# The DRAM exchange of transposed probability blocks: its quadrant writes split over two issuing queues, with some deferred to the next iteration

A Trainium2 kernel in Tile, reviewed for correctness before it was run.

## The reference

~~~python
import numpy as np
import jax
import jax.numpy as jnp
def _softmax(x, axis=-1):
    return jax.nn.softmax(x, axis=axis)
def _gelu(x):
    return jax.nn.gelu(x, approximate=True)
def _silu(x):
    return jax.nn.silu(x)
def _sigmoid(x):
    return jax.nn.sigmoid(x)
def _layernorm(x, axis=-1, eps=1e-05):
    m = jnp.mean(x, axis=axis, keepdims=True)
    v = jnp.var(x, axis=axis, keepdims=True)
    return (x - m) / jnp.sqrt(v + eps)
def _scatter_add(tgt, idx, src, axis=0):
    return tgt.at[idx].add(src)
def _segment_sum(src, seg, n):
    return jax.ops.segment_sum(src, seg, n)
kernel_name = 'mk_adaln_ffn_d2_seqx_r8_d34ab4'
def setup_inputs(seed: int=0):
    np.random.seed(seed)
    _w = jnp.asarray
    def _rec_inputs():
        import jax
        import jax.numpy as jnp
        _rk = jax.random.key(seed)
        x = -0.000125 + 0.9999 * jax.random.normal(jax.random.fold_in(_rk, 1), (8, 128, 512), jnp.float32)
        _lenS = 128 - jax.random.randint(jax.random.fold_in(_rk, 7), (8,), 0, max(1, 128 // 4) + 1, jnp.int32)
        _lenS2 = 128 - jax.random.randint(jax.random.fold_in(_rk, 8), (8,), 0, max(1, 128 // 4) + 1, jnp.int32)
        itok_B_3_7 = jax.random.randint(jax.random.fold_in(_rk, 11), (8,), 3, 8, jnp.int32)
        itok_Bx16_0_63 = jax.random.randint(jax.random.fold_in(_rk, 12), (8, 16), 0, 64, jnp.int32)
        itok_B_207_1644 = jax.random.randint(jax.random.fold_in(_rk, 13), (8,), 207, 1645, jnp.int32)
        return (x, itok_B_3_7, itok_Bx16_0_63, itok_B_207_1644)
    x, itok_B_3_7, itok_Bx16_0_63, itok_B_207_1644 = _rec_inputs()
    def _L0_cond_setup():
        import jax, jax.numpy as jnp
        import numpy as np
        MAX_LORAS, OUT, IN = (8, 512, 512)
        B, S = (4, 256)
        key = jax.random.key(seed)
        k1, k2, k3 = jax.random.split(key, 3)
        x = jax.random.normal(k1, (B, S, IN), dtype=jnp.float32)
        weight = jax.random.normal(k2, (MAX_LORAS, OUT, IN), dtype=jnp.float32) * 0.02
        adapter_ids = jax.random.randint(k3, (B,), 0, MAX_LORAS, dtype=jnp.int32)
        return {'x': x, 'weight': weight, 'adapter_ids': adapter_ids}
    _L0_cond_all = _L0_cond_setup()
    _L0_cond_in = {k: v for k, v in _L0_cond_all.items() if k in ('weight',)}
    del _L0_cond_all
    def _L0_ffn_setup():
        import jax, jax.numpy as jnp
        import numpy as np
        B, S, D_IN, D_OUT = (2, 256, 512, 512)
        E, K, R = (8, 2, 16)
        SCALING = 32.0 / 16.0
        key = jax.random.key(seed)
        ks = jax.random.split(key, 6)
        x = jax.random.normal(ks[0], (B, S, D_IN), dtype=jnp.float32)
        gate_w = jax.random.normal(ks[1], (E, D_IN), dtype=jnp.float32) * 0.02
        base_w = jax.random.normal(ks[2], (D_OUT, D_IN), dtype=jnp.float32) * 0.02
        base_b = jax.random.normal(ks[3], (D_OUT,), dtype=jnp.float32) * 0.02
        lora_A = jax.random.normal(ks[4], (E, R, D_IN), dtype=jnp.float32) * 0.02
        lora_B = jax.random.normal(ks[5], (E, D_OUT, R), dtype=jnp.float32) * 0.02
        return {'x': x, 'gate_w': gate_w, 'base_w': base_w, 'base_b': base_b, 'lora_A': lora_A, 'lora_B': lora_B}
    _L0_ffn_all = _L0_ffn_setup()
    _L0_ffn_in = {k: v for k, v in _L0_ffn_all.items() if k in ('gate_w', 'base_w', 'base_b', 'lora_A', 'lora_B')}
    del _L0_ffn_all
    def _L1_cond_setup():
        import jax, jax.numpy as jnp
        import numpy as np
        B, S, HID = (4, 128, 512)
        D, HQ, HK = (128, 32, 8)
        PAGES, PSIZE, NPP = (64, 32, 16)
        THETA = 10000.0
        EPS = 1e-06
        SCALE = 1.0 / float(np.sqrt(D))
        def _rmsnorm(t, w):
            var = jnp.mean(t * t, axis=-1, keepdims=True)
            return t * jax.lax.rsqrt(var + EPS) * w
        def _rope(t, pos):
            inv_freq = 1.0 / THETA ** (jnp.arange(0, D, 2, dtype=jnp.float32) / D)
            freqs = pos[..., None].astype(jnp.float32) * inv_freq
            cos = jnp.cos(freqs)[:, :, None, :]
            sin = jnp.sin(freqs)[:, :, None, :]
            t1, t2 = (t[..., :D // 2], t[..., D // 2:])
            return jnp.concatenate([t1 * cos - t2 * sin, t2 * cos + t1 * sin], axis=-1)
        key = jax.random.key(seed)
        ks = jax.random.split(key, 10)
        x = jax.random.normal(ks[0], (B, S, HID), jnp.float32)
        Wq = jax.random.normal(ks[1], (HQ * D, HID), jnp.float32) * 0.02
        Wk = jax.random.normal(ks[2], (HK * D, HID), jnp.float32) * 0.02
        Wv = jax.random.normal(ks[3], (HK * D, HID), jnp.float32) * 0.02
        Wo = jax.random.normal(ks[4], (HID, HQ * D), jnp.float32) * 0.02
        q_norm_w = jax.random.uniform(ks[5], (D,), jnp.float32)
        k_norm_w = jax.random.uniform(ks[6], (D,), jnp.float32)
        k_cache = jax.random.normal(ks[7], (PAGES, PSIZE, HK, D), jnp.float32)
        v_cache = jax.random.normal(ks[8], (PAGES, PSIZE, HK, D), jnp.float32)
        block_table = jnp.arange(B * NPP, dtype=jnp.int32).reshape(B, NPP)
        cache_seqlens = jax.random.randint(ks[9], (B,), 0, 475).astype(jnp.int32)
        return dict(x=x, Wq=Wq, Wk=Wk, Wv=Wv, Wo=Wo, q_norm_w=q_norm_w, k_norm_w=k_norm_w, k_cache=k_cache, v_cache=v_cache, block_table=block_table, cache_seqlens=cache_seqlens)
    _L1_cond_all = _L1_cond_setup()
    _L1_cond_in = {k: v for k, v in _L1_cond_all.items() if k in ('Wq', 'Wk', 'Wv', 'Wo', 'q_norm_w', 'k_norm_w', 'k_cache', 'v_cache')}
    del _L1_cond_all
    def _L1_ffn_setup():
        import jax, jax.numpy as jnp
        import numpy as np
        IN_F = 512
        OUT_F = 512
        RANK = 8
        NUM_EXPERTS = 64
        TOP_K = 16
        ROUTER_DIM = 16
        ALPHA = 32
        SCALING = ALPHA / TOP_K
        BOTTLENECK = NUM_EXPERTS * RANK
        key = jax.random.key(seed)
        ks = jax.random.split(key, 5)
        x = jax.random.normal(ks[0], (4, 512, IN_F), dtype=jnp.float32)
        bound_a = float(np.sqrt(6.0 / IN_F))
        A_w = jax.random.uniform(ks[1], (BOTTLENECK, IN_F), jnp.float32, -bound_a, bound_a)
        B_w = jax.random.normal(ks[2], (OUT_F, BOTTLENECK), dtype=jnp.float32) * 0.02
        Wq_w = jax.random.normal(ks[3], (ROUTER_DIM, IN_F), dtype=jnp.float32) * 0.02
        keys = jax.random.normal(ks[4], (NUM_EXPERTS, ROUTER_DIM), dtype=jnp.float32) * 0.01
        return {'x': x, 'A_w': A_w, 'B_w': B_w, 'Wq_w': Wq_w, 'keys': keys}
    _L1_ffn_all = _L1_ffn_setup()
    _L1_ffn_in = {k: v for k, v in _L1_ffn_all.items() if k in ('A_w', 'B_w', 'Wq_w', 'keys')}
    del _L1_ffn_all
    return {'x': x, 'itok_B_3_7': itok_B_3_7, 'itok_Bx16_0_63': itok_Bx16_0_63, 'itok_B_207_1644': itok_B_207_1644, 'L0_cond_weight': _L0_cond_in['weight'], 'L0_ffn_gate_w': _L0_ffn_in['gate_w'], 'L0_ffn_base_w': _L0_ffn_in['base_w'], 'L0_ffn_base_b': _L0_ffn_in['base_b'], 'L0_ffn_lora_A': _L0_ffn_in['lora_A'], 'L0_ffn_lora_B': _L0_ffn_in['lora_B'], 'L1_cond_Wq': _L1_cond_in['Wq'], 'L1_cond_Wk': _L1_cond_in['Wk'], 'L1_cond_Wv': _L1_cond_in['Wv'], 'L1_cond_Wo': _L1_cond_in['Wo'], 'L1_cond_q_norm_w': _L1_cond_in['q_norm_w'], 'L1_cond_k_norm_w': _L1_cond_in['k_norm_w'], 'L1_cond_k_cache': _L1_cond_in['k_cache'], 'L1_cond_v_cache': _L1_cond_in['v_cache'], 'L1_ffn_A_w': _L1_ffn_in['A_w'], 'L1_ffn_B_w': _L1_ffn_in['B_w'], 'L1_ffn_Wq_w': _L1_ffn_in['Wq_w'], 'L1_ffn_keys': _L1_ffn_in['keys']}
def reference(x, itok_B_3_7, itok_Bx16_0_63, itok_B_207_1644, L0_cond_weight, L0_ffn_gate_w, L0_ffn_base_w, L0_ffn_base_b, L0_ffn_lora_A, L0_ffn_lora_B, L1_cond_Wq, L1_cond_Wk, L1_cond_Wv, L1_cond_Wo, L1_cond_q_norm_w, L1_cond_k_norm_w, L1_cond_k_cache, L1_cond_v_cache, L1_ffn_A_w, L1_ffn_B_w, L1_ffn_Wq_w, L1_ffn_keys):
    import jax
    import jax.numpy as jnp
    def _L0_cond_ref(x, weight, adapter_ids):
        import jax, jax.numpy as jnp
        import numpy as np
        MAX_LORAS, OUT, IN = (8, 512, 512)
        B, S = (4, 256)
        w = weight[adapter_ids]
        return jnp.einsum('bsi,boi->bso', x, w)
    def _L0_ffn_ref(x, gate_w, base_w, base_b, lora_A, lora_B):
        import jax, jax.numpy as jnp
        import numpy as np
        B, S, D_IN, D_OUT = (2, 256, 512, 512)
        E, K, R = (8, 2, 16)
        SCALING = 32.0 / 16.0
        gate_logits = jnp.einsum('bsd,ed->bse', x, gate_w)
        weights, selected = jax.lax.top_k(gate_logits, K)
        weights = jax.nn.softmax(weights.astype(jnp.float32), axis=2).astype(x.dtype)
        result = jnp.einsum('bsd,od->bso', x, base_w) + base_b
        w_full = jnp.sum(jax.nn.one_hot(selected, E, dtype=x.dtype) * weights[..., None], axis=2)
        low = jnp.einsum('bsd,erd->ebsr', x, lora_A)
        lora_out = jnp.einsum('ebsr,eor,bse->bso', low, lora_B, w_full)
        result = result + SCALING * lora_out
        return result
    def _L1_cond_ref(x, Wq, Wk, Wv, Wo, q_norm_w, k_norm_w, k_cache, v_cache, block_table, cache_seqlens):
        import jax, jax.numpy as jnp
        import numpy as np
        B, S, HID = (4, 128, 512)
        D, HQ, HK = (128, 32, 8)
        PAGES, PSIZE, NPP = (64, 32, 16)
        THETA = 10000.0
        EPS = 1e-06
        SCALE = 1.0 / float(np.sqrt(D))
        def _rmsnorm(t, w):
            var = jnp.mean(t * t, axis=-1, keepdims=True)
            return t * jax.lax.rsqrt(var + EPS) * w
        def _rope(t, pos):
            inv_freq = 1.0 / THETA ** (jnp.arange(0, D, 2, dtype=jnp.float32) / D)
            freqs = pos[..., None].astype(jnp.float32) * inv_freq
            cos = jnp.cos(freqs)[:, :, None, :]
            sin = jnp.sin(freqs)[:, :, None, :]
            t1, t2 = (t[..., :D // 2], t[..., D // 2:])
            return jnp.concatenate([t1 * cos - t2 * sin, t2 * cos + t1 * sin], axis=-1)
        bsz, seqlen, _ = x.shape
        q = jnp.einsum('bsd,ed->bse', x, Wq).reshape(bsz, seqlen, HQ, D)
        k = jnp.einsum('bsd,ed->bse', x, Wk).reshape(bsz, seqlen, HK, D)
        v = jnp.einsum('bsd,ed->bse', x, Wv).reshape(bsz, seqlen, HK, D)
        q = _rmsnorm(q, q_norm_w)
        k = _rmsnorm(k, k_norm_w)
        pos = cache_seqlens[:, None] + jnp.arange(seqlen)[None, :]
        q = _rope(q, pos)
        k = _rope(k, pos)
        L = NPP * PSIZE
        kc = k_cache[block_table].reshape(bsz, L, HK, D)
        vc = v_cache[block_table].reshape(bsz, L, HK, D)
        k_all = jnp.concatenate([kc, k], axis=1)
        v_all = jnp.concatenate([vc, v], axis=1)
        valid_c = jnp.arange(L)[None, :] < cache_seqlens[:, None]
        valid = jnp.concatenate([valid_c, jnp.ones((bsz, seqlen), dtype=bool)], axis=1)
        rep = HQ // HK
        k_all = jnp.repeat(k_all, rep, axis=2)
        v_all = jnp.repeat(v_all, rep, axis=2)
        scores = jnp.einsum('bqhd,bkhd->bhqk', q, k_all) * SCALE
        scores = jnp.where(valid[:, None, None, :], scores, -1e+30)
        probs = jax.nn.softmax(scores, axis=-1)
        o = jnp.einsum('bhqk,bkhd->bqhd', probs, v_all)
        o = o.reshape(bsz, seqlen, HQ * D)
        return jnp.einsum('bse,de->bsd', o, Wo)
    def _L1_ffn_ref(x, A_w, B_w, Wq_w, keys):
        import jax, jax.numpy as jnp
        import numpy as np
        IN_F = 512
        OUT_F = 512
        RANK = 8
        NUM_EXPERTS = 64
        TOP_K = 16
        ROUTER_DIM = 16
        ALPHA = 32
        SCALING = ALPHA / TOP_K
        BOTTLENECK = NUM_EXPERTS * RANK
        q = jnp.einsum('bsd,rd->bsr', x, Wq_w)
        scores = jnp.einsum('bsr,er->bse', q, keys)
        top_vals, top_idx = jax.lax.top_k(scores, TOP_K)
        top_w = jax.nn.softmax(top_vals, axis=-1)
        gate = jnp.sum(jax.nn.one_hot(top_idx, NUM_EXPERTS, dtype=top_w.dtype) * top_w[..., None], axis=-2)
        z = jnp.einsum('bsd,nd->bsn', x, A_w)
        z = z.reshape(*z.shape[:-1], NUM_EXPERTS, RANK)
        z_gated = (z * gate[..., None]).reshape(*z.shape[:-2], BOTTLENECK)
        out = jnp.einsum('bsn,on->bso', z_gated, B_w) * SCALING
        return out
    x = x + _L0_ffn_ref(_L0_cond_ref(x, L0_cond_weight, itok_B_3_7), L0_ffn_gate_w, L0_ffn_base_w, L0_ffn_base_b, L0_ffn_lora_A, L0_ffn_lora_B)
    x = x + _L1_ffn_ref(_L1_cond_ref(x, L1_cond_Wq, L1_cond_Wk, L1_cond_Wv, L1_cond_Wo, L1_cond_q_norm_w, L1_cond_k_norm_w, L1_cond_k_cache, L1_cond_v_cache, itok_Bx16_0_63, itok_B_207_1644), L1_ffn_A_w, L1_ffn_B_w, L1_ffn_Wq_w, L1_ffn_keys)
    return x
_drawn_inputs = setup_inputs
def setup_inputs(seed=0):
    import zlib
    import numpy as np
    out = dict(_drawn_inputs(seed))
    spreads = {}
    factors = {'L0_ffn_gate_w': 2.886,
     'L0_ffn_base_b': 3.072,
     'L1_cond_Wq': 8.0,
     'L1_cond_Wk': 8.0,
     'L1_cond_Wv': 8.0,
     'L1_cond_Wo': 8.0,
     'L1_cond_q_norm_w': 8.0,
     'L1_cond_k_norm_w': 8.0,
     'L1_cond_k_cache': 8.0,
     'L1_cond_v_cache': 8.0,
     'L1_ffn_A_w': 8.0,
     'L1_ffn_B_w': 8.0,
     'L1_ffn_Wq_w': 8.0,
     'L1_ffn_keys': 8.0}
    for name, (base, spread) in spreads.items():
        noise = np.random.default_rng([zlib.crc32(name.encode()), seed]).standard_normal(out[name].shape)
        drawn = base * np.exp(spread * noise) if base else spread * noise
        out[name] = jnp.asarray(drawn.astype(out[name].dtype))
    for name, factor in factors.items():
        out[name] = (out[name] * factor).astype(out[name].dtype)
    return out
~~~

## The kernel before

This version passed the check below.

Parts that the change does not touch are left out, as marked.

~~~python
from contextlib import ExitStack
import concourse.bass as bass
import concourse.tile as tile
from concourse import mybir
from concourse.bass import ds
from concourse.masks import make_identity
from concourse._compat import with_exitstack
F32 = mybir.dt.float32
I32 = mybir.dt.int32
AF = mybir.ActivationFunctionType
ALU = mybir.AluOpType
AX = mybir.AxisListType
PSUM = bass.MemoryType.PSUM
P = 128
B = 8
S = 128
DM = 512
NC = DM // P
E0, K0, R0 = 8, 2, 16
SC0 = 2.0
D = 128
HKV, REP = 8, 4
NH = REP + 1
PAGES, PSIZE, NPP = 64, 32, 16
L = NPP * PSIZE
LC = L // P
NK = L + S
GH = 2
NQ = HKV // GH
HW = NH // 2 * D + D
QD = P // 32
PW = REP * (LC + 1) * 32
XW = PW + NH * 32
EPS = 1e-6
SCALE = D ** -0.5
E1, R1, RD = 64, 8, 16
SC1 = 2.0
WARM = 32
TINY = 2.0 ** -60
EXPONENT = 0x7F800000
BIG = 3.0e38
MASKED = 1.0e30
PI = 3.141592653589793
PI_LOW = 3.1415925
INV_2PI = 0.15915494309189535
ROUND = 12582912.0
# ... lines 47 to 75 left out
):
# ... lines 77 to 88 left out
    const = ctx.enter_context(tc.tile_pool(name="const", bufs=1))
    keep = ctx.enter_context(tc.tile_pool(name="keep", bufs=1))
    wp = ctx.enter_context(tc.tile_pool(name="wp", bufs=1))
    kvp = ctx.enter_context(tc.tile_pool(name="kvp", bufs=2))
    ids = const.tile([1, B], I32, name="ids")
    nc.sync.dma_start(out=ids, in_=lora_ids)
    pg = const.tile([1, B * NPP], I32, name="pg")
    vrow = const.tile([P, NQ, B * LC], I32, name="vrow")
    ident = const.tile([P, P], F32, name="ident")
    make_identity(nc, ident)
    half_pi = const.tile([P, 1], F32, name="half_pi")
    nc.gpsimd.memset(half_pi, PI / 2)
    mhalf = const.tile([P, NH], F32, name="mhalf")
    nc.gpsimd.memset(mhalf, -0.5)
    nw = const.tile([P, 2, D], F32, name="nw")
# ... lines 104 to 107 left out
    kidx = const.tile([P, NK], F32, name="kidx")
    nc.gpsimd.memset(kidx[:, L:], -BIG)
    lenf = const.tile([P, B], F32, name="lenf")
    up = const.tile([P, B], F32, name="up")
    down = const.tile([P, B], F32, name="down")
    eps = const.tile([P, B], F32, name="eps")
    cos = const.tile([P, B, D // 2], F32, name="cos")
    sin = const.tile([P, B, D // 2], F32, name="sin")
    xo = keep.tile([P, B // 2, 7, 2, S], F32, name="xo")
    yp = ctx.enter_context(tc.tile_pool(name="yp", bufs=3))
    dram = ctx.enter_context(tc.tile_pool(name="dram", bufs=1, space=bass.MemoryType.DRAM))
    y_d = [dram.tile([P, DM], F32, name=f"yd_{b}") for b in range(B)]
    x1_d = [dram.tile([P, DM], F32, name=f"x1d_{b}") for b in range(B)]
    ya_t = {}
    def load_y(st):
        t = yp.tile([P, DM], F32, tag="ya", name=f"ya_{st}")
        nc.sync.dma_start(out=t, in_=y_d[st % B])
        ya_t[st] = t
    wq_t, wo_t = {}, {}
# ... lines 127 to 145 left out
    def load_o(g, first=0, end=REP):
        if first == 0:
            wo_t[g] = wp.tile([P, REP, DM], F32, tag="wo", name=f"wo_{g}", bufs=GH + 1)
# ... lines 149 to 152 left out
    def gather(step, first=0, end=NPP):
        hf, b = divmod(step, B)
        if first == 0:
            kv_t[step] = (
                kvp.tile([P, NPP, GH, PSIZE], F32, tag="kt", name=f"kt_{step}"),
                kvp.tile([P, LC, GH * D], F32, tag="vt", name=f"vt_{step}", bufs=3),
            )
        kt, vt = kv_t[step]
        for j in range(first, end):
            at = b * NPP + j
            page = nc.sync.value_load(pg[0:1, at : at + 1])
            nc.sync.dma_start(
                out=kt[:, j, :, :].rearrange("p g t -> p (g t)"),
                in_=kc[hf, ds(page, 1)].rearrange("o p f -> p (o f)"),
            )
    def gather_v(step, first=0, end=LC):
        hf, b = divmod(step, B)
        for c in range(first, end):
            at = b * LC + c
            nc.gpsimd.indirect_dma_start(
                out=kv_t[step][1][:, c, :],
                out_offset=None,
                in_=vc,
                in_offset=bass.IndirectOffsetOnAxis(ap=vrow[:, hf, at : at + 1], axis=0),
            )
    ps_s = ctx.enter_context(tc.tile_pool(name="ps_s", bufs=2, space=PSUM))
    ps_1 = ctx.enter_context(tc.tile_pool(name="ps_1", bufs=1, space=PSUM))
    def bank(tag, name):
        return ps_1.tile([P, DM], F32, tag=tag, name=name)
    def banks(name):
        return ps_s.tile([P, 2 * DM], F32, tag="s", name=name)
    pj = ctx.enter_context(tc.tile_pool(name="pj", bufs=1))
    units = [(st, st // B * GH + j) for st in range(NQ * B) for j in range(GH)]
    NU = len(units)
    rs_t, qk_t, vn_t, tab_t, c_t, part_t = {}, {}, {}, {}, {}, {}
    def make_tables(st):
        b = st % B
        t = pj.tile([P, 2, 4, D // 2], F32, tag="tab", name=f"tab_{st}", bufs=2)
# ... lines 191 to 196 left out
    PRODUCTS = {
# ... lines 198 to 205 left out
    def project(k, j, products):
        pr, g = k % (B // 2), k // (B // 2) * GH + j
        key = k, j
        for i in products:
# ... lines 210 to 217 left out
            if i == 1:
                part_t[key] = pj.tile([P, HW], F32, tag="u", name=f"u_{k}_{j}")
                nc.scalar.copy(part_t[key], ps)
                c_t[4 * k + j] = pj.tile([P, 2 * HW], F32, tag="c0", name=f"c0_{k}_{j}", bufs=2)
                c_t[4 * k + 2 + j] = pj.tile([P, 2 * HW], F32, tag="c1", name=f"c1_{k}_{j}", bufs=2)
# ... lines 223 to 236 left out
    def project_whole(k, j, r, c):
        u = 4 * k + 2 * r + j
        if u not in c_t:
            c_t[u] = pj.tile([P, 2 * HW], F32, tag=f"c{r}", name=f"c{r}_{k}_{j}", bufs=2)
# ... lines 241 to 252 left out
    def norms(u):
        cs, b = c_t[u], units[u][0] % B
        ss = pj.tile([P, NH], F32, tag="ss", name=f"ss_{u}", bufs=5)
        sq = pj.tile([P, D], F32, tag="sq", name=f"sq_{u}")
# ... lines 257 to 259 left out
        vn = pj.tile([P, D], F32, tag="vn", name=f"vn_{u}", bufs=6)
# ... lines 261 to 263 left out
        rs = pj.tile([P, NH], F32, tag="rs", name=f"rs_{u}", bufs=5)
        nc.gpsimd.tensor_tensor(rs, ss, mhalf, ALU.pow)
        rs_t[u] = rs
    def rotate_q(u):
        cs, tab = c_t[u], tab_t[units[u][0]]
        q = cs.rearrange("p (x n) -> p x n", x=2)[:, :, : 2 * D]
        ca = pj.tile([P, NH, 2, D // 2], F32, tag="ca", name=f"ca_{u}")
        sa = pj.tile([P, NH, 2, D // 2], F32, tag="sa", name=f"sa_{u}")
# ... lines 272 to 281 left out
    def rotate_k(u):
        cs, rs, tab = c_t.pop(u), rs_t[u], tab_t[units[u][0]]
        ca, sa = qk_t[u]
        for i, o in enumerate((ca, sa)):
# ... lines 286 to 297 left out
    def transpose_qk(u, home=None):
        qk = qk_t.pop(u)
        t = banks(f"tq_{u}")
        for h in range(NH):
# ... lines 302 to 304 left out
        if home is None:
            home = pj.tile([P, NH * S], F32, tag="qkT", name=f"qkT_{u}", bufs=2)
        nc.scalar.copy(home, t[:, : NH * S])
        qkT_t[u] = home.rearrange("p (h s) -> p h s", h=NH)
    with ExitStack() as l0:
        w0p = l0.enter_context(tc.tile_pool(name="w0p", bufs=1))
        p2 = l0.enter_context(tc.tile_pool(name="l0_2", bufs=2))
        sm = l0.enter_context(tc.tile_pool(name="l0_s", bufs=2))
        loaded = {}
        def l0_load(b):
            xT = p2.tile([P, NC, S], F32, tag="xT", name=f"xT_{b}", bufs=3)
            eng = nc.scalar if b == 0 else nc.sync
            eng.dma_start(out=xT.rearrange("p c n -> p (c n)"), in_=xt[b])
            if b == 0:
                nc.scalar.dma_start(out=glw.rearrange("p c n -> p (c n)"), in_=gate_low)
            wt = wt_home.pop(b)
            a = nc.sync.value_load(ids[0:1, b : b + 1])
            at = (0, P, 2 * P, DM) if b == 0 else (0, DM)
            for n, end in zip(at, at[1:]):
                nc.sync.dma_start(
                    out=wt.rearrange("p o n -> p (o n)")[:, NC * n : NC * end],
                    in_=w0[ds(a, 1), :, NC * n : NC * end].rearrange("e p n -> p (e n)"),
                )
            loaded[b] = [xT, wt]
        def l0_load_x(b):
            xb = p2.tile([P, DM], F32, tag="xb", name=f"xb_{b}", bufs=3)
            nc.sync.dma_start(out=xb, in_=x[b])
            loaded[b].append(xb)
        glw = w0p.tile([P, NC, E0 + E0 * R0], F32, name="glw")
        bww = w0p.tile([P, NC, DM], F32, name="bww")
        lb = w0p.tile([P, DM], F32, name="lb")
        bias = yp.tile([P, DM], F32, tag="ya", name="bias")
        wt_home = {}
        pairs = [wp.tile([P, 7, 2 * HW], F32, tag="wqkv", name=f"wqkv_{i}", bufs=GH) for i in (0, 1)]
# ... lines 339 to 342 left out
        for b in (5, 6, 7):
            wt_7 = wp.tile([P, NC, DM], F32, tag="wo", name=f"wt_{b}", bufs=GH + 1)
            wt_home[b] = wt_7
        wt_home[4] = w0p.tile([P, NC, DM], F32, name="wt_4")
        l0_load(0)
        nc.sync.dma_start(out=bww, in_=base_w.rearrange("(c p) n -> p c n", p=P))
        l0_load(1)
        nc.sync.dma_start(out=lb, in_=lora_b)
        nc.sync.dma_start(out=pg, in_=pages)
        nc.sync.dma_start(out=bias, in_=base_b.to_broadcast([P, DM]))
        l0_load_x(0)
        l0_load(2)
# ... lines 355 to 362 left out
        pf = w0p.tile([P, 1], F32, name="pf")
# ... lines 364 to 370 left out
        vpg = w0p.tile([P, B * LC], I32, name="vpg")
        for i in range(QD):
            nc.gpsimd.dma_start(
                out=vpg[i * 32 : (i + 1) * 32], in_=vpages[i : i + 1].to_broadcast([32, B * LC])
            )
        own = w0p.tile([P, 1], I32, name="own")
        nc.gpsimd.iota(own, pattern=[[0, 1]], base=0, channel_multiplier=1)
        def l0_rows():
            nc.vector.tensor_scalar(own, own, PSIZE - 1, None, ALU.bitwise_and)
            nc.vector.tensor_scalar(vpg, vpg, PSIZE, None, ALU.mult)
            nc.vector.tensor_tensor(vpg, vpg, own.to_broadcast([P, B * LC]), ALU.add)
            for i in range(NQ):
                nc.vector.tensor_scalar(vrow[:, i], vpg, i * PAGES * PSIZE, None, ALU.add)
        leni = w0p.tile([P, B], I32, name="leni")
        nc.gpsimd.dma_start(out=leni, in_=lens.to_broadcast([P, B]))
        fr = w0p.tile([P, D // 2], F32, name="fr")
        nc.gpsimd.dma_start(out=fr, in_=inv_freq.to_broadcast([P, D // 2]))
        ang = yp.tile([P, B, D // 2], F32, tag="ya", name="ang")
        kk = yp.tile([P, B, D // 2], F32, tag="ya", name="kk")
        def l0_angles(part):
            if part == 0:
                nc.vector.tensor_copy(lenf, leni)
                pos = w0p.tile([P, B], F32, name="pos")
                nc.vector.tensor_scalar(pos, lenf, pf, None, ALU.add)
                nc.vector.tensor_tensor(
                    ang,
# ... lines 397 to 400 left out
                nc.vector.tensor_scalar(kk, ang, INV_2PI, ROUND, ALU.mult, ALU.add)
                nc.vector.tensor_scalar(kk, kk, ROUND, None, ALU.subtract)
            elif part == 1:
                for c in (C1, C2, C3):
# ... lines 405 to 412 left out
        def l0_adapter(b, first):
            xT, wt, xb = loaded[b]
            if first:
                cp_t[b] = banks(f"cp_{b}")
                lg_t[b] = sm.tile([P, E0 + 8], F32, tag="lg", name=f"lg_{b}")
# ... lines 418 to 427 left out
            if not first:
                cT_t[b] = p2.tile([P, NC, S], F32, tag="cT", name=f"cT_{b}")
                nc.scalar.copy(cT_t[b].rearrange("p c s -> p (c s)"), cp_t[b][:, :DM])
        def l0_base(b):
            cT = cT_t.pop(b)
            xb = loaded.pop(b)[2]
            gl = cp_t.pop(b)[:, DM : DM + E0 + E0 * R0]
            for c in range(NC):
                nc.tensor.matmul(
# ... lines 437 to 439 left out
            for c in range(NC):
                nc.tensor.matmul(
                    out=bp, lhsT=cT[:, c, :], rhs=bww[:, c, :], start=(c == 0), stop=False
                )
            lg = lg_t.pop(b)
            nc.vector.tensor_copy(lg[:, :E0], gl[:, :E0])
            top = sm.tile([P, 8], F32, tag="top", name=f"top_{b}")
            nc.vector.max(out=top, in_=lg[:, :E0])
            nv = sm.tile([P, 1], F32, tag="nv", name=f"nv_{b}")
            nc.vector.tensor_scalar_mul(nv, top[:, 0:1], -1.0)
            nc.vector.memset(top[:, K0:], BIG)
            rep = sm.tile([P, E0 + 8], F32, tag="rep", name=f"rep_{b}")
            nc.vector.match_replace(out=rep, in_to_replace=top, in_values=lg, imm_value=-BIG)
            ex = sm.tile([P, E0], F32, tag="ex", name=f"ex_{b}")
            nc.scalar.activation(ex, lg[:, :E0], AF.Exp, bias=nv)
            wf = sm.tile([P, E0], F32, tag="wf", name=f"wf_{b}")
            nc.vector.tensor_tensor(wf, rep[:, :E0], lg[:, :E0], ALU.not_equal)
            nc.vector.tensor_tensor(wf, wf, ex, ALU.mult)
            den = sm.tile([P, 1], F32, tag="den", name=f"den_{b}")
# ... lines 459 to 461 left out
            low = p2.tile([P, E0, R0], F32, tag="low", name=f"low_{b}")
# ... lines 463 to 470 left out
        def l0_turn_low(b):
# ... lines 472 to 474 left out
            lowT_t[b] = p2.tile([P, S], F32, tag="lowT", name=f"lowT_{b}")
            nc.scalar.copy(lowT_t[b], tp[:, :S])
        def l0_experts(b):
            bp, low, xb = state.pop(b)
            nc.tensor.matmul(out=bp, lhsT=lowT_t.pop(b), rhs=lb, start=False, stop=True)
            x1 = p2.tile([P, DM], F32, tag="x1", name=f"x1_{b}")
            nc.vector.tensor_tensor(x1, bp, xb, ALU.add)
            nc.sync.dma_start(out=x1_d[b], in_=x1)
            s, d = up[:, b : b + 1], down[:, b : b + 1]
            nc.vector.reduce_max(d, x1, axis=AX.X, apply_absolute_value=True)
            nc.vector.tensor_scalar(d, d, TINY, None, ALU.max)
            nc.vector.reciprocal(s, d)
            nc.vector.tensor_scalar(s.bitcast(I32), s.bitcast(I32), EXPONENT, None, ALU.bitwise_and)
            nc.scalar.activation(xb, x1, AF.Copy, scale=s)
            nc.vector.reciprocal(d, s)
            nc.gpsimd.tensor_scalar(eps[:, b : b + 1], s, s, EPS, ALU.mult, ALU.mult)
            state[b] = xb
        def l0_turn(b):
            x1 = state.pop(b)
            tp = banks(f"x1tp_{b}") if b >= B - 2 else bank("q", f"x1tp_{b}")
            for c in range(NC):
# ... lines 496 to 566 left out
    def f_weights(piece):
        if piece == 0:
            w = wp.tile([P, 7 * 2 * HW], F32, tag="wqkv", name="fw", bufs=GH)
# ... lines 570 to 588 left out
    def f_turn(b, sb, psum):
        yb = ya_t.pop((NQ - 1) * B + b)
        tp = psum("tp", [P, NC, S])
        for c in range(NC):
            nc.tensor.transpose(tp[:, c, :], yb[:, c * P : (c + 1) * P], ident)
        yT = sb("yT", [P, NC, S])
        nc.scalar.copy(yT, tp)
        return yT
    def f_project(b, yT, sb, psum):
        sp = psum("r", [P, E1])
        for c in range(NC):
            nc.tensor.matmul(
                out=sp,
                lhsT=yT[:, c, :],
                rhs=fw_t["s"][:, c, :],
                start=(c == 0),
                stop=(c == NC - 1),
            )
        z = psum("z", [P, DM])
        for c in range(NC):
            nc.tensor.matmul(
                out=z,
                lhsT=yT[:, c, :],
                rhs=fw_t["a"][:, c, :],
                start=(c == 0),
                stop=(c == NC - 1),
            )
        return sp, z
    def f_gate(b, sp, z, sb, psum):
        sc = sb("sc", [P, E1])
        nc.vector.tensor_copy(sc, sp)
        top = sb("top", [P, 8])
        nc.vector.max(out=top, in_=sc)
        nv = sb("nv", [P, 1])
        nc.vector.tensor_scalar_mul(nv, top[:, 0:1], -1.0)
        r1 = sb("r1", [P, E1])
        nc.vector.match_replace(out=r1, in_to_replace=top, in_values=sc, imm_value=-BIG)
        top2 = sb("top2", [P, 8])
        nc.vector.max(out=top2, in_=r1)
        r2 = sb("r2", [P, E1])
        nc.vector.match_replace(out=r2, in_to_replace=top2, in_values=r1, imm_value=-BIG)
        ex = sb("ex", [P, E1])
        nc.scalar.activation(ex, sc, AF.Exp, bias=nv)
        wf = sb("wf", [P, E1])
        nc.vector.tensor_tensor(wf, r2, sc, ALU.not_equal)
        nc.vector.tensor_tensor(wf, wf, ex, ALU.mult)
        den = sb("den", [P, 1])
        nc.vector.reduce_sum(den, wf, axis=AX.X)
        nc.vector.reciprocal(den, den)
        nc.vector.tensor_scalar(wf, wf, den, SC1, ALU.mult, ALU.mult)
        zg = sb("zg", [P, DM])
        nc.vector.tensor_tensor(
            zg.rearrange("p (e r) -> p e r", e=E1),
            z.rearrange("p (e r) -> p e r", e=E1),
            wf.unsqueeze(2).to_broadcast([P, E1, R1]),
            ALU.mult,
        )
        zg_t[b] = zg
    zT_t = {}
    def z_turn(b, tp, sb):
        zg = zg_t.pop(b)
        for c in range(NC):
            nc.tensor.transpose(tp[:, c * S : (c + 1) * S], zg[:, c * P : (c + 1) * P], ident)
        zT = sb("zT", [P, NC, S])
        nc.scalar.copy(zT.rearrange("p c s -> p (c s)"), tp)
        zT_t[b] = zT
    with ExitStack() as l1:
        wk1 = l1.enter_context(tc.tile_pool(name="l1_1", bufs=1))
        wk2 = l1.enter_context(tc.tile_pool(name="l1_2", bufs=2))
        pp = l1.enter_context(tc.tile_pool(name="l1_p", bufs=3))
        sm = l1.enter_context(tc.tile_pool(name="l1_s", bufs=5))
        dram_x = l1.enter_context(
            tc.tile_pool(name="dram_x", bufs=3, space=bass.MemoryType.DRAM)
        )
        p_t, pb_t, pT_t, den_t, o_t, oT_t, y_t = {}, {}, {}, {}, {}, {}, {}
        mask_t, px_t, qkb_t = {}, {}, {}
        def make_mask(st):
            b = st % B
            m = wk1.tile([P, NK], F32, tag="mask", name=f"mask_{st}")
            nc.vector.tensor_scalar(m, kidx, lenf[:, b : b + 1], MASKED, ALU.is_ge, ALU.mult)
            mask_t[st] = m
        def new_pb(u):
            if u == 0:
                pb_t[u] = xo.rearrange("p r x c s -> p r (x c s)")[:, :, 8 * S : 8 * S + PW]
                return
            pb_t[u] = wk1.tile([P, QD, XW], F32, tag="pb", name=f"pb_{u}")
        def blocks_qk(u, w):
            nc.vector.transpose(
                pb_t[w][:, :, PW:].rearrange("p i (h a) -> p h i a", a=32),
                qk_t.pop(u).rearrange("p h t d -> p h (t d)").rearrange(
                    "p h (i a) -> p h i a", a=32
                ),
            )
        s_t = {}
        def scores(u, h):
            st, g = units[u]
            kt, _ = kv_t[st]
            qkT = qkT_t[u]
            s = banks(f"s_{u}_{h}")
            nc.tensor.matmul(
                out=s[:, :L], lhsT=qkT[:, h, :], rhs=kt[:, :, g % GH, :], start=True, stop=True
            )
            nc.tensor.matmul(
                out=s[:, L:NK], lhsT=qkT[:, h, :], rhs=qkT[:, REP, :], start=True, stop=True
            )
            s_t[u, h] = s
        def mask_exp(u, h):
            st, g = units[u]
            p = pp.tile([P, NK], F32, tag="p", name=f"p_{u}_{h}")
            low = sm.tile([P, 1], F32, tag="low", name=f"low_{u}_{h}")
            nc.vector.tensor_tensor_reduce(
                out=p,
                in0=s_t.pop((u, h))[:, :NK],
                in1=mask_t[st],
                scale=rs_t[u][:, h : h + 1],
                scalar=BIG,
                op0=ALU.add,
                op1=ALU.min,
                accum_out=low,
            )
            den = sm.tile([P, 1], F32, tag="den", name=f"den_{u}_{h}")
            nc.scalar.activation(p, p, AF.Exp, bias=low, scale=-1.0, accum_out=den)
            p_t[u, h], den_t[u, h] = p, den
        def normalize(u, h):
            den = den_t.pop((u, h))
            nc.vector.reciprocal(den, den)
            nc.gpsimd.tensor_scalar(p_t[u, h], p_t[u, h], den, 1.0, ALU.mult, ALU.mult)
        def blocks(u, h):
            w = (LC + 1) * 32
            nc.vector.transpose(
                pb_t[u][:, :, h * w : (h + 1) * w].rearrange("p i (j a) -> p j i a", a=32),
                p_t.pop((u, h)).rearrange("p (j i a) -> p j i a", i=QD, a=32),
            )
        def exchange_out(u):
            pb = pb_t.pop(u)
            m = dram_x.tile([QD, 32, QD, XW], F32, tag="px", name=f"px_{u}")
            w = XW if u + 2 in range(3, NU) else PW
            for i in range(QD):
                nc.sync.dma_start(
                    out=m[:, :, i, :w].rearrange("k b f -> b k f"),
                    in_=pb[i * 32 : (i + 1) * 32, :, :w],
                )
            px_t[u] = m
        def exchange_in(u):
            m = px_t.pop(u).rearrange("k b i f -> (k b) i f")
            if u + 2 in range(3, NU):
                qkb = wk1.tile([P, QD, NH * 32], F32, tag="qkb", name=f"qkb_{u + 2}")
                nc.sync.dma_start(out=qkb, in_=m[:, :, PW:])
                qkb_t[u + 2] = qkb
            pT = wk2.tile([P, QD, PW], F32, tag="pT", name=f"pT_{u}")
            nc.sync.dma_start(out=pT, in_=m[:, :, :PW])
            pT_t[u] = pT
        def heads_qk(u):
            qkT = pj.tile([P, NH * S], F32, tag="qkT", name=f"qkT_{u}", bufs=2)
            qkT = qkT.rearrange("p (h s) -> p h s", h=NH)
            nc.scalar.copy(
                qkT.rearrange("p h (i a) -> p h i a", a=32),
                qkb_t.pop(u).rearrange("p i (h a) -> p h i a", a=32),
            )
            qkT_t[u] = qkT
        def values(u):
            st, g = units[u]
            _, vt = kv_t[st]
            j = g % GH
            pT = pT_t.pop(u).rearrange("p i (h j a) -> p j i h a", h=REP, a=32)
            o = bank("o", f"o_{u}")
            for c in range(LC + 1):
                nc.tensor.matmul(
                    out=o,
                    lhsT=vt[:, c, j * D : (j + 1) * D] if c < LC else vn_t.pop(u),
                    rhs=pT[:, c],
                    start=(c == 0),
                    stop=(c == LC),
                )
            o_t[u] = o
        def evict_o(u):
            oT = wk1.tile([P, REP, S], F32, tag="oT", name=f"oT_{u}")
            nc.scalar.copy(
                oT.rearrange("p h (i a) -> p h i a", a=32),
                o_t.pop(u).rearrange("p (i h a) -> p h i a", i=QD, h=REP),
            )
            oT_t[u] = oT
        def output(u, h):
            st, g = units[u]
            j = g % GH
            if h == 0 and j == 0:
                y_t[st] = bank("y", f"y_{st}")
            nc.tensor.matmul(
                out=y_t[st],
                lhsT=oT_t[u][:, h, :],
                rhs=wo_t[g][:, h, :],
                start=(h == 0 and j == 0),
                stop=(h == REP - 1 and j == GH - 1),
            )
        def add_output(u):
            st, g = units[u]
            del oT_t[u]
            if g % GH < GH - 1:
                return
            y = y_t.pop(st)
            last = st >= (NQ - 1) * B
            if g < GH:
                ya_t[st] = yp.tile([P, DM], F32, tag="ya", name=f"ya_{st}")
                nc.vector.tensor_copy(ya_t[st], y)
            else:
                t = y_home[st % B] if last and st % B < 4 else ya_t[st]
                nc.vector.tensor_tensor(t, y, ya_t[st], ALU.add)
                ya_t[st] = t
            if not last:
                nc.sync.dma_start(out=y_d[st % B], in_=ya_t.pop(st))
        LAST = {NU - 5 + b: b for b in range(B - 1)}
        y_home, yT_t, room_t = {}, {}, {}
        def rooms():
            w = wp.tile([P, 7 * 2 * HW], F32, tag="wqkv", name="rooms", bufs=GH)
            at = [0]
            def part(size):
                at[0] += size
                return w[:, at[0] - size : at[0]]
            for b in range(B - 1):
                room_t["zg", b] = part(DM)
            for i in range(2):
                room_t["yT", i] = part(DM)
                room_t["small", i] = part(352)
        def room(b):
            at = [0]
            def sb(n, shape):
                if n in ("yT", "zg", "zT"):
                    v = room_t[n, b if n != "yT" else b % 2]
                    return v if len(shape) == 2 else v.rearrange("p (c s) -> p c s", c=shape[1])
                at[0] += -(-shape[1] // 8) * 8
                return room_t["small", b % 2][:, at[0] - -(-shape[1] // 8) * 8 :][:, : shape[1]]
            def psum(n, shape):
                t = bank("kv" if n == "z" else "q", f"f{n}_{b}")
                if len(shape) == 2:
                    return t[:, : shape[1]]
                t = t[:, : shape[1] * shape[2]]
                return t.rearrange("p (c s) -> p c s", c=shape[1])
            return sb, psum
        def iteration(u):
            on = lambda v: 0 <= v < NU
            fb = LAST.get(u)
            r, group = u % 16, (u // 16 + 1) * GH
            f = room(fb) if fb is not None else None
            if u % 4 == 3:
                k, j, four = (u + 5) // 4, 0, True
            elif u % 4 == 0:
                k, j, four = (u + 4) // 4, 0, False
            elif u % 4 == 1:
                k, j, four = (u + 3) // 4, 1, True
            else:
                k, j, four = (u + 2) // 4, 1, False
            slots = ()
            if 2 < u and k < NU // 4:
                slots = (1, 2, 6) if four else (4, 5, 3)
            st = u // GH
            pages = on(u) and 1 < st + 1 < NQ * B
            first, end = ((0, 10), (10, NPP))[u % GH]
            if pages:
                gather(st + 1, first, first + 3)
            if on(u - 1):
                exchange_in(u - 1)
            if pages:
                gather(st + 1, first + 3, end)
            if pages:
                gather_v(st + 1, u % GH * LC // GH, (u % GH + 1) * LC // GH)
            if on(u + 3) and u % GH == 1:
                make_tables(units[u + 3][0])
            if u % GH == 0 and B <= st - 1 < NQ * B:
                load_y(st - 1)
            if on(u - 3):
                evict_o(u - 3)
            if u >= NU and fb is not None:
                yT_t[fb] = f_turn(fb, *f)
            if u > NU:
                z = u - NU - 1
                z_turn(z, bank("q" if z else "kv", f"ztp_{z}"), lambda n, shape: y_home[
                    z
                ].rearrange("p (c s) -> p c s", c=NC))
            for h in range(REP):
                if on(u):
                    scores(u, h)
                    mask_exp(u, h)
                    if h > 0:
                        normalize(u, h - 1)
                    if h == 1:
                        if u == 2:
                            rotate(4)
                        elif u == 3:
                            sums_q(1, 3, 2)
                        elif u == 4:
                            sums_q(1, 4, 1)
                        elif r in (10, 11, 12, 13) and u < NU - 8:
                            sums_q(group + r // 12, *((3, 2), (4, 1))[r % 2])
                    if h == 2:
                        new_pb(u)
                        if u + 2 in range(3, NU):
                            blocks_qk(u + 2, u)
                    if h > 1:
                        blocks(u, h - 2)
                    if h == 1 and u == NU - 5:
                        f_fold(f[1])
                    if h == 2 and fb is not None:
                        yT_t[fb] = f_turn(fb, *f)
                if on(u - 3):
                    output(u - 3, h)
                if h > 0 and slots:
                    project(k, j, slots[h - 1 : h])
                if u < 3 and h in (1, 3):
                    project_whole(1, *[(0, 1, h // 2), (1, h // 2, 1), (1, h // 2, 0)][u])
            if on(u - 3):
                add_output(u - 3)
            if on(u + 1) and (u + 1) % GH == 0:
                make_mask(units[u + 1][0])
            if u + 1 in range(3, NU):
                heads_qk(u + 1)
            if u < NU - 8:
                if r in (8, 9, 10, 11):
                    load_q(group + r // 10, r % 2, r % 2 + 2)
                if r in (12, 13):
                    load_o(group, r % 2 * 2, r % 2 * 2 + 2)
            if 16 < u < NU and r in (1, 2):
                load_o(group - 1, r * 2 - 2, r * 2)
            if NU - 8 < u < NU - 2:
                f_weights(u - NU + 7)
            if u == 2:
                sums_q(0, 1)
            if on(u):
                normalize(u, REP - 1)
            if u == 0:
                norms(4)
            elif 4 < u + 3 < NU:
                norms(u + 3)
            if on(u):
                blocks(u, REP - 2)
                blocks(u, REP - 1)
                exchange_out(u)
            if 4 < u + 3 < NU:
                rotate(u + 3)
                if four and slots:
                    project(k, j, (7,))
            if u in (2, 5, 7, 9):
                sums_x({2: 2, 5: 3, 7: 0, 9: 1}[u])
            if u == NU - 14:
                t = wp.tile([P, 4 * DM], F32, tag="wo", name="y_home", bufs=GH + 1)
                y_home.update({b: t[:, b * DM : (b + 1) * DM] for b in range(4)})
            if u == NU - 6:
                rooms()
            if fb is not None:
                f_gate(fb, *f_project(fb, yT_t.pop(fb), *f), *f)
            if on(u - 2):
                values(u - 2)
        make_mask(0)
        gather(1, 8)
        for u in range(NU + 3):
            iteration(u)
    with ExitStack() as l2:
        p2 = l2.enter_context(tc.tile_pool(name="f_2", bufs=2))
        sm = l2.enter_context(tc.tile_pool(name="f_s", bufs=3))
        x1_t, first_t = {}, {}
        def home(b):
            def sb(n, shape):
                pool = p2 if n in ("yT", "zg", "zT") else sm
                return pool.tile(shape, F32, tag=n, name=f"f{n}_{b}")
            t = banks(f"fp_{b}")
            def psum(n, shape):
                v = t[:, DM:] if n == "z" else t[:, :DM] if n == "tp" else t[:, : shape[1]]
                return v.rearrange("p (c s) -> p c s", c=NC) if n == "tp" else v
            return sb, psum
        def f_load_x(b):
            x1 = p2.tile([P, DM], F32, tag="x1", name=f"fx1_{b}", bufs=4)
            nc.sync.dma_start(out=x1, in_=x1_d[b])
            x1_t[b] = x1
        def f_begin(b):
            sb, psum = home(b)
            first_t[b] = f_turn(b, sb, psum), sb, psum
        def f_first(b):
            yT, sb, psum = first_t.pop(b)
            f_gate(b, *f_project(b, yT, sb, psum), sb, psum)
        def f_turn_z(t):
            b = t
            sb = lambda n, shape: p2.tile(shape, F32, tag=n, name=f"f{n}_{b}")
            z_turn(b, bank("q" if t % 2 else "kv", f"ztp_{t}"), sb)
        def f_second(t):
            b = t
            zT, x1 = zT_t.pop(b), x1_t.pop(b)
            ot = p2.tile([P, DM], F32, tag="ot", name=f"ot_{t}")
            n = DM // 2 if t == B - 1 else DM
            for k in range(0, DM, n):
                op = bank("kv" if k else "y" if t % 2 else "o", f"op_{t}_{k}")
                for c in range(NC):
                    nc.tensor.matmul(
                        out=op[:, k : k + n],
                        lhsT=zT[:, c, :],
                        rhs=fw_t["b"][:, c, k : k + n],
                        start=(c == 0),
                        stop=(c == NC - 1),
                    )
                nc.vector.tensor_tensor(
                    ot[:, k : k + n], op[:, k : k + n], x1[:, k : k + n], ALU.add
                )
                nc.sync.dma_start(out=out[b, :, k : k + n], in_=ot[:, k : k + n])
            if t + 4 < B:
                f_load_x(t + 4)
        for t in range(4):
            f_load_x(t)
        f_second(0)
        f_begin(7)
        f_turn_z(2)
        f_second(1)
        f_first(7)
        for t in range(3, B):
            f_turn_z(t)
            f_second(t - 1)
        f_second(B - 1)
def kernel(
    x,
    itok_B_3_7,
    itok_Bx16_0_63,
    itok_B_207_1644,
    L0_cond_weight,
    L0_ffn_gate_w,
    L0_ffn_base_w,
    L0_ffn_base_b,
    L0_ffn_lora_A,
    L0_ffn_lora_B,
    L1_cond_Wq,
    L1_cond_Wk,
    L1_cond_Wv,
    L1_cond_Wo,
    L1_cond_q_norm_w,
    L1_cond_k_norm_w,
    L1_cond_k_cache,
    L1_cond_v_cache,
    L1_ffn_A_w,
    L1_ffn_B_w,
    L1_ffn_Wq_w,
    L1_ffn_keys,
):
    import numpy as np
    import concourse.bacc as bacc
    from concourse.bass_utils import run_bass_kernel_spmd
    wq = L1_cond_Wq.reshape(HKV, REP * D, DM)
    wk = L1_cond_Wk.reshape(HKV, D, DM)
    wv = L1_cond_Wv.reshape(HKV, D, DM)
    arrays = {
        "x": x,
        "xt": x.reshape(B, S, NC, P).transpose(0, 3, 2, 1).reshape(B, P, NC * S),
        "lora_ids": itok_B_3_7.reshape(1, B),
        "pages": itok_Bx16_0_63.reshape(1, B * NPP),
        "vpages": itok_Bx16_0_63.reshape(B * LC, QD).T,
        "lens": itok_B_207_1644.reshape(1, B),
        "w0": L0_cond_weight.reshape(E0, NC, P, NC, P)
        .transpose(0, 4, 1, 3, 2)
        .reshape(E0, P, NC * DM),
        "base_w": L0_ffn_base_w.T,
        "base_b": L0_ffn_base_b.reshape(1, DM),
        "gate_low": np.concatenate([L0_ffn_gate_w, L0_ffn_lora_A.reshape(E0 * R0, DM)])
        .reshape(E0 + E0 * R0, NC, P)
        .transpose(2, 1, 0)
        .reshape(P, NC * (E0 + E0 * R0)),
# ... lines 1049 to 1072 left out
    args = [
        nc.dram_tensor(k, v.shape, mybir.dt.from_np(v.dtype), kind="ExternalInput").ap()
        for k, v in arrays.items()
    ]
    args.append(nc.dram_tensor("out_x", (B, S, DM), F32, kind="ExternalOutput").ap())
    with tile.TileContext(nc) as tc:
        adaln_ffn_kernel(tc, *args)
    return run_bass_kernel_spmd(nc, [arrays], core_ids=[0]).results[0]["out_x"]
~~~

## The change

`exchange_out` sends each unit's 32x32-transposed blocks to a DRAM tile in four quadrant writes, and `exchange_in` reads them back with the partitions regrouped. The change keeps quadrants 0 and 1 on the sync queue and issues quadrants 2 and 3 from the scalar queue, which shares the issue time. For units where `u % 16` is 9 to 13, within `8 < u < NU - 8`, the two scalar writes are held back as a closure. They are issued in the next iteration after `evict_o`, so that ScalarE does not wait on them at the end of a busy iteration.

~~~diff
--- before.py
+++ after.py
@@ -720,16 +720,20 @@
                 p_t.pop((u, h)).rearrange("p (j i a) -> p j i a", i=QD, a=32),
             )
         def exchange_out(u):
             pb = pb_t.pop(u)
-            m = dram_x.tile([QD, 32, QD, XW], F32, tag="px", name=f"px_{u}")
+            m = px_t[u] = dram_x.tile([QD, 32, QD, XW], F32, tag="px", name=f"px_{u}")
             w = XW if u + 2 in range(3, NU) else PW
-            for i in range(QD):
-                nc.sync.dma_start(
-                    out=m[:, :, i, :w].rearrange("k b f -> b k f"),
-                    in_=pb[i * 32 : (i + 1) * 32, :, :w],
-                )
-            px_t[u] = m
+            def write(eng, *quadrants):
+                for i in quadrants:
+                    eng.dma_start(
+                        out=m[:, :, i, :w].rearrange("k b f -> b k f"),
+                        in_=pb[i * 32 : (i + 1) * 32, :, :w],
+                    )
+            write(nc.sync, 0, 1)
+            if u % 16 in (9, 10, 11, 12, 13) and 8 < u < NU - 8:
+                return write
+            write(nc.scalar, 2, 3)
         def exchange_in(u):
             m = px_t.pop(u).rearrange("k b i f -> (k b) i f")
             if u + 2 in range(3, NU):
                 qkb = wk1.tile([P, QD, NH * 32], F32, tag="qkb", name=f"qkb_{u + 2}")
@@ -823,8 +827,9 @@
                     return t[:, : shape[1]]
                 t = t[:, : shape[1] * shape[2]]
                 return t.rearrange("p (c s) -> p c s", c=shape[1])
             return sb, psum
+        late_t = []
         def iteration(u):
             on = lambda v: 0 <= v < NU
             fb = LAST.get(u)
             r, group = u % 16, (u // 16 + 1) * GH
@@ -856,8 +861,10 @@
             if u % GH == 0 and B <= st - 1 < NQ * B:
                 load_y(st - 1)
             if on(u - 3):
                 evict_o(u - 3)
+            if late_t:
+                late_t.pop()(nc.scalar, 2, 3)
             if u >= NU and fb is not None:
                 yT_t[fb] = f_turn(fb, *f)
             if u > NU:
                 z = u - NU - 1
@@ -920,9 +927,11 @@
                 norms(u + 3)
             if on(u):
                 blocks(u, REP - 2)
                 blocks(u, REP - 1)
-                exchange_out(u)
+                late_t.append(exchange_out(u))
+                if late_t[-1] is None:
+                    late_t.pop()
             if 4 < u + 3 < NU:
                 rotate(u + 3)
                 if four and slots:
                     project(k, j, (7,))
~~~

## The check

The check is the build for the chip, then a run in the instruction-level simulator with its race detector on. The run must end, and the outputs must be finite and agree with the reference within bounds. The ways it can end:

A. it passes
B. a data race: two accesses to the same memory (SBUF, PSUM or DRAM) that nothing orders, a PSUM bank conflict among them
C. a semaphore race: a wait that different increments can meet, or an increment or clear that is not ordered with a wait and can change what the wait sees
D. deadlock or hang: instructions wait on each other for ever, whether the build finds the cycle, the simulator stops, or the run times out
E. NaN or inf turns up in an output or on the way
F. wrong values: finite, but they differ from the reference by more than the check allows
G. a read of memory that was never written or still holds another tile's data, or an access out of bounds
H. the build refuses the kernel: no space, an operand or instruction that the hardware rules do not allow, or a check of the builder such as low-precision accumulation
I. the chip stops the program with an error

## The review, before the run

**Which trips take the new path.** `NQ = 4`, `B = 8` and `GH = 2` give `NU = 64`. The condition `u % 16 in (9, 10, 11, 12, 13) and 8 < u < NU - 8` holds for u = 9–13, 25–29 and 41–45. On those trips only `write(nc.sync, 0, 1)` runs inside `exchange_out`, and the closure is appended to `late_t`. All other units write four quadrants at once, and their `None` is popped again.

**Order of the deferred write against its reader (least trusted place).** Take u = 9.
- The end of `iteration(9)` writes `m[:, :, 0]` and `m[:, :, 1]` of `px_9`.
- `iteration(10)` runs `if on(u - 1): exchange_in(u - 1)` near its top, which is `exchange_in(9)`.
- Only later, after `evict_o(u - 3)`, does `late_t.pop()(nc.scalar, 2, 3)` run.

`exchange_in(9)` reads all four values of `i`. First comes `in_=m[:, :, PW:]` into `qkb_11`, then `in_=m[:, :, :PW]` into `pT_9`. The view `"k b i f -> (k b) i f"` drops nothing. Quadrants 2 and 3 therefore have no write traced before this read.

Tile derives dependencies from the order in which the code issues accesses. The read waits for the quadrant 0 and 1 writes only. The late write becomes a write-after-read that waits for the read. Scheduling cannot repair this, because the recorded edge points the wrong way.

**What the bytes hold.** `px` has `bufs=3`, so in rotation `px_9` takes the slot of `px_6`. That tile wrote all four quadrants at width `XW` = 800 (`PW` = 640 plus 160). The unwritten half of `px_9` is thus finite data of an earlier tile. The simulator refuses a read of bytes that still belong to an earlier tile, so the run should stop at the read into `qkb_11` or `pT_9`.

If DRAM tiles escaped that rule, queries 64–127 of unit 9 would use another unit's probabilities. Unit 11 would also take stale q and k for those tokens. That would be a gross value error.

**Race detector.** If `px_9` reuses the bytes of `px_6`, the release of `px_6` orders its read before `px_9`'s first write. The late write is ordered after the early read. Nothing is unordered; the order is simply wrong.

**Source buffer `pb` (`bufs=1`).** The closure still reads `pb_9` in iteration 10. The first write of `pb_10` comes later, from `blocks_qk` at h == 2, and must wait for that DMA. Safe.

**Deadlock.** The scalar DMA waits for `exchange_in(9)`. That read waits for the sync writes, the `pT` slot freed by `values(7)` in iteration 9, and the `qkb` slot freed by `heads_qk(10)` in iteration 9. All of these precede it, so there is no cycle.

**Closure variables.** `m`, `pb` and `w` are locals of one `exchange_out` call, so later units do not rebind them. `px_t.pop(u)` does not affect `m`.

**List `late_t`.** Each iteration pops before it appends, so it never holds more than one entry. The last closures, from u = 13, 29 and 45, are drained in iterations 14, 30 and 46.

**Queue split on ordinary units.** `write(nc.scalar, 2, 3)` precedes `exchange_in` in code order, so Tile orders the read behind both queues' writes. They are plain float32 copies with the same access patterns as before, so the scalar queue is legal for them. Safe.

**Space and numerics.** No tile, tag or buffer count changes, and no arithmetic changes.

The five trips in each of three groups of 16 carry the fault, and the first is u = 9. Moving the deferred write ahead of `exchange_in(u - 1)` would close it.

Chances: A 3%, B 4%, C 1%, D 2%, E 2%, F 12%, G 74%, H 1%, I 1%.
Forecast: G.

## The result

The version produced NaN or inf.

~~~text
NonfiniteError: px_9_2441 has 40960 nan elements, 50%
~~~

## The repair

A later version passed the same check. Against the failing version:

~~~diff
--- before.py
+++ after.py
@@ -844,32 +844,32 @@
                 k, j, four = (u + 2) // 4, 1, False
             slots = ()
             if 2 < u and k < NU // 4:
                 slots = (1, 2, 6) if four else (4, 5, 3)
             st = u // GH
             pages = on(u) and 1 < st + 1 < NQ * B
             first, end = ((0, 10), (10, NPP))[u % GH]
             if pages:
                 gather(st + 1, first, first + 3)
+            if on(u - 3):
+                evict_o(u - 3)
+            if late_t:
+                late_t.pop()(nc.scalar, 2, 3)
             if on(u - 1):
                 exchange_in(u - 1)
             if pages:
                 gather(st + 1, first + 3, end)
             if pages:
                 gather_v(st + 1, u % GH * LC // GH, (u % GH + 1) * LC // GH)
             if on(u + 3) and u % GH == 1:
                 make_tables(units[u + 3][0])
             if u % GH == 0 and B <= st - 1 < NQ * B:
                 load_y(st - 1)
-            if on(u - 3):
-                evict_o(u - 3)
-            if late_t:
-                late_t.pop()(nc.scalar, 2, 3)
             if u >= NU and fb is not None:
                 yT_t[fb] = f_turn(fb, *f)
             if u > NU:
                 z = u - NU - 1
                 z_turn(z, bank("q" if z else "kv", f"ztp_{z}"), lambda n, shape: y_home[
                     z
                 ].rearrange("p (c s) -> p c s", c=NC))
             for h in range(REP):
                 if on(u):
~~~

## Why

The cause is the order in which the code issues two things inside one iteration. For the held-back units, `exchange_out(u)` issues only `write(nc.sync, 0, 1)` and returns the closure. `NU` is 64, so the test `u % 16 in (9, 10, 11, 12, 13) and 8 < u < NU - 8` first holds at u = 9.

In code order the events for unit 9 are:
1. At the end of `iteration(9)`, quadrants 0 and 1 of `px_9` are written, and the closure goes into `late_t`.
2. Near the top of `iteration(10)`, `if on(u - 1): exchange_in(u - 1)` reads `px_9` back for all four values of `i`.
3. After `evict_o(u - 3)`, `late_t.pop()(nc.scalar, 2, 3)` writes quadrants 2 and 3.

Tile takes its dependencies from this order. Of the four writes to `px_9`, the reads can wait only for the two already issued, and the late writes become writes after those reads. No scheduling can turn that edge round.

The message fits the first read to the element. In `exchange_in(9)`, unit 11 lies in `range(3, NU)`, so the first DMA is `nc.sync.dma_start(out=qkb, in_=m[:, :, PW:])`. `PW` is 4 × 5 × 32 = 640 and `XW` is 640 + 5 × 32 = 800. That read covers 128 × 4 × 160 = 81,920 elements. Two of its four quadrants are missing, which is 128 × 2 × 160 = 40,960, or 50%. The read into `pT_9` would have shown 163,840 instead. The tool stopped at the `qkb` read, before any arithmetic used the values.

The repair moves the `late_t` block above `exchange_in(u - 1)`. All four quadrants of `px_9` are then issued before either read, so Tile makes the reads wait for both queues. This is a cure: the right bytes are in place when they are read.

The `evict_o` lines move with the block, which keeps that ScalarE copy ahead of the scalar-queue DMAs in code order. They touch `o_t` and `oT`, not `px`, and have no part in the fault. Moving the `late_t` block alone was not run.

The split over two queues is not at fault. `write(nc.scalar, 2, 3)` for ordinary units is unchanged in the repaired version, which passed.

The evidence does not settle why the missing half was NaN. `dram_x` has `bufs=3`, and units 3 to 8 write all four quadrants at full width, so a slot taken in rotation would have held finite data. The simulator may blank a DRAM tile when it is allocated, give each tile its own memory, or Tile may have allotted a slot whose tail was never written. Nothing shown distinguishes these.

## On a chip

Yes, by the code: the read would not wait for quadrants 2 and 3, so half of `qkb_11` and `pT_9` would come from whatever the DRAM slot held, with no error needed. The likely result is wrong attention for tokens 64–127 of each held-back unit such as 9, and for all tokens of the unit two later such as 11, because every token there also scores against the stale keys of tokens 64–127. The values would be leftovers rather than NaN. This rests on the code order alone; no chip run is shown.

## The review in hindsight

The review named the cause: `exchange_in(9)` is issued before the deferred write, two of the four quadrants are missing, and u = 9 is the first such trip. It chose G where the result is E.

The step that cost the letter was "The unwritten half of `px_9` is thus finite data of an earlier tile", followed by the claim that the simulator would refuse the read. It took slot rotation for a DRAM pool as given and assumed that the earlier-tile rule covers DRAM tiles. Its only fallback was stale finite values. Its text does not mention that the simulator might show the missing half as NaN, and it gave E 2%.

The kernel's code does not say how the simulator treats a reused DRAM tile. What the code supports is that half of the first read has no write from this tile before it. That fits G, E and F, so the chances should have been spread over them.

The review did not count the first read. From `PW` = 640 and `XW` = 800, both of which it had, 40,960 missing elements out of 81,920 follow before any run.

## What to carry to other kernels

When a write is deferred into a later loop trip, find every read of that buffer after the write's old place, in either trip, and check that the deferred call stands before the first of them in code order. Tile orders accesses as they are issued, so a write placed after its reader becomes a write after a read, and no wait can mend it. When a tool reports a count of bad elements, match it against the shape of each candidate read: here 81,920 against 327,680 elements picked out the read, and the 50% fits two missing quadrants of four.
